# Pacing of the embedding-row gathers on the GpSimd queue

A Trainium2 kernel in raw Bass, reviewed for correctness before it was run.

## The reference

~~~python
import numpy as np
import jax
import jax.numpy as jnp
def _softmax(x, axis=-1):
    return jax.nn.softmax(x, axis=axis)
def _gelu(x):
    return jax.nn.gelu(x, approximate=True)
def _silu(x):
    return jax.nn.silu(x)
def _sigmoid(x):
    return jax.nn.sigmoid(x)
def _layernorm(x, axis=-1, eps=1e-05):
    m = jnp.mean(x, axis=axis, keepdims=True)
    v = jnp.var(x, axis=axis, keepdims=True)
    return (x - m) / jnp.sqrt(v + eps)
def _scatter_add(tgt, idx, src, axis=0):
    return tgt.at[idx].add(src)
def _segment_sum(src, seg, n):
    return jax.ops.segment_sum(src, seg, n)
kernel_name = 'mk_dlrm_tower_d1_rec_r8_b32020'
def setup_inputs(seed: int=0):
    np.random.seed(seed)
    _w = jnp.asarray
    def _rec_inputs():
        import jax
        import jax.numpy as jnp
        _tk = jax.random.key(seed)
        ids = jnp.stack([jax.random.randint(jax.random.fold_in(_tk, 200 + f), (512,), 0, v, jnp.int32) for f, v in enumerate([1000, 125000, 1000, 12500, 12500, 12500, 1000, 12500, 1000, 1250, 125000, 1250, 1250, 1000, 1000, 1250, 1000, 1250, 125000, 1000, 1250, 1000, 12500, 1000, 1000, 1000])], axis=1)
        tbl_0 = 0.05 * jax.random.normal(jax.random.fold_in(_tk, 500 + 0), (1000, 64), jnp.float32)
        tbl_1 = 0.05 * jax.random.normal(jax.random.fold_in(_tk, 500 + 1), (125000, 64), jnp.float32)
        tbl_2 = 0.05 * jax.random.normal(jax.random.fold_in(_tk, 500 + 2), (1000, 64), jnp.float32)
        tbl_3 = 0.05 * jax.random.normal(jax.random.fold_in(_tk, 500 + 3), (12500, 64), jnp.float32)
        tbl_4 = 0.05 * jax.random.normal(jax.random.fold_in(_tk, 500 + 4), (12500, 64), jnp.float32)
        tbl_5 = 0.05 * jax.random.normal(jax.random.fold_in(_tk, 500 + 5), (12500, 64), jnp.float32)
        tbl_6 = 0.05 * jax.random.normal(jax.random.fold_in(_tk, 500 + 6), (1000, 64), jnp.float32)
        tbl_7 = 0.05 * jax.random.normal(jax.random.fold_in(_tk, 500 + 7), (12500, 64), jnp.float32)
        tbl_8 = 0.05 * jax.random.normal(jax.random.fold_in(_tk, 500 + 8), (1000, 64), jnp.float32)
        tbl_9 = 0.05 * jax.random.normal(jax.random.fold_in(_tk, 500 + 9), (1250, 64), jnp.float32)
        tbl_10 = 0.05 * jax.random.normal(jax.random.fold_in(_tk, 500 + 10), (125000, 64), jnp.float32)
        tbl_11 = 0.05 * jax.random.normal(jax.random.fold_in(_tk, 500 + 11), (1250, 64), jnp.float32)
        tbl_12 = 0.05 * jax.random.normal(jax.random.fold_in(_tk, 500 + 12), (1250, 64), jnp.float32)
        tbl_13 = 0.05 * jax.random.normal(jax.random.fold_in(_tk, 500 + 13), (1000, 64), jnp.float32)
        tbl_14 = 0.05 * jax.random.normal(jax.random.fold_in(_tk, 500 + 14), (1000, 64), jnp.float32)
        tbl_15 = 0.05 * jax.random.normal(jax.random.fold_in(_tk, 500 + 15), (1250, 64), jnp.float32)
        tbl_16 = 0.05 * jax.random.normal(jax.random.fold_in(_tk, 500 + 16), (1000, 64), jnp.float32)
        tbl_17 = 0.05 * jax.random.normal(jax.random.fold_in(_tk, 500 + 17), (1250, 64), jnp.float32)
        tbl_18 = 0.05 * jax.random.normal(jax.random.fold_in(_tk, 500 + 18), (125000, 64), jnp.float32)
        tbl_19 = 0.05 * jax.random.normal(jax.random.fold_in(_tk, 500 + 19), (1000, 64), jnp.float32)
        tbl_20 = 0.05 * jax.random.normal(jax.random.fold_in(_tk, 500 + 20), (1250, 64), jnp.float32)
        tbl_21 = 0.05 * jax.random.normal(jax.random.fold_in(_tk, 500 + 21), (1000, 64), jnp.float32)
        tbl_22 = 0.05 * jax.random.normal(jax.random.fold_in(_tk, 500 + 22), (12500, 64), jnp.float32)
        tbl_23 = 0.05 * jax.random.normal(jax.random.fold_in(_tk, 500 + 23), (1000, 64), jnp.float32)
        tbl_24 = 0.05 * jax.random.normal(jax.random.fold_in(_tk, 500 + 24), (1000, 64), jnp.float32)
        tbl_25 = 0.05 * jax.random.normal(jax.random.fold_in(_tk, 500 + 25), (1000, 64), jnp.float32)
        _rk = jax.random.fold_in(_tk, 7)
        r_dense_t = 7.22013e-05 + 1.00017 * jax.random.normal(jax.random.fold_in(_rk, 101), (512, 256), jnp.float32)
        W_top1 = 0.0360844 * jax.random.normal(jax.random.fold_in(_tk, 801), (768, 512), jnp.float32)
        W_top2 = 0.0441942 * jax.random.normal(jax.random.fold_in(_tk, 802), (512, 256), jnp.float32)
        W_top3 = 0.0625 * jax.random.normal(jax.random.fold_in(_tk, 803), (256, 1), jnp.float32)
        b_top1 = jnp.zeros((512,), jnp.float32)
        b_top2 = jnp.zeros((256,), jnp.float32)
        return (r_dense_t, ids, tbl_0, tbl_1, tbl_2, tbl_3, tbl_4, tbl_5, tbl_6, tbl_7, tbl_8, tbl_9, tbl_10, tbl_11, tbl_12, tbl_13, tbl_14, tbl_15, tbl_16, tbl_17, tbl_18, tbl_19, tbl_20, tbl_21, tbl_22, tbl_23, tbl_24, tbl_25, W_top1, b_top1, W_top2, b_top2, W_top3)
    r_dense_t, ids, tbl_0, tbl_1, tbl_2, tbl_3, tbl_4, tbl_5, tbl_6, tbl_7, tbl_8, tbl_9, tbl_10, tbl_11, tbl_12, tbl_13, tbl_14, tbl_15, tbl_16, tbl_17, tbl_18, tbl_19, tbl_20, tbl_21, tbl_22, tbl_23, tbl_24, tbl_25, W_top1, b_top1, W_top2, b_top2, W_top3 = _rec_inputs()
    def _L0_rec_setup():
        import jax, jax.numpy as jnp
        import numpy as np
        EPS = 1e-05
        NI = 33
        TRIL_I, TRIL_J = np.tril_indices(NI, k=-1)
        def layer_norm(x, g, b):
            m = jnp.mean(x, axis=-1, keepdims=True)
            v = jnp.mean(jnp.square(x - m), axis=-1, keepdims=True)
            return (x - m) * jax.lax.rsqrt(v + EPS) * g + b
        key = jax.random.key(seed)
        ks = jax.random.split(key, 8)
        B, D_DENSE, N_SP, D_SP = (4096, 256, 26, 64)
        E, PROJ, MAXD, NFLAT = (128, 32, 512, 528)
        dense_t = jax.random.normal(ks[0], (B, D_DENSE), dtype=jnp.float32)
        sparse_t = jax.random.normal(ks[1], (B, N_SP, D_SP), dtype=jnp.float32)
        Wd = jax.random.normal(ks[2], (E, D_DENSE), dtype=jnp.float32) / np.sqrt(D_DENSE)
        Ws = jax.random.normal(ks[3], (E, D_SP), dtype=jnp.float32) / np.sqrt(D_SP)
        Wsi = jax.random.normal(ks[4], (PROJ, N_SP), dtype=jnp.float32) / np.sqrt(N_SP)
        Wl = jax.random.normal(ks[5], (MAXD, NFLAT), dtype=jnp.float32) / np.sqrt(NFLAT)
        gd = jnp.ones((E,), jnp.float32)
        bd = jnp.zeros((E,), jnp.float32)
        gs = jnp.ones((E,), jnp.float32)
        bs = jnp.zeros((E,), jnp.float32)
        gsi = jnp.ones((PROJ,), jnp.float32)
        bsi = jnp.zeros((PROJ,), jnp.float32)
        gl = jnp.ones((MAXD,), jnp.float32)
        bl = jnp.zeros((MAXD,), jnp.float32)
        return {'dense_t': dense_t, 'sparse_t': sparse_t, 'Wd': Wd, 'gd': gd, 'bd': bd, 'Ws': Ws, 'gs': gs, 'bs': bs, 'Wsi': Wsi, 'gsi': gsi, 'bsi': bsi, 'Wl': Wl, 'gl': gl, 'bl': bl, 'dims_in_use': 384}
    _L0_rec_all = _L0_rec_setup()
    _L0_rec_in = {k: v for k, v in _L0_rec_all.items() if k in ('Wd', 'gd', 'bd', 'Ws', 'gs', 'bs', 'Wsi', 'gsi', 'bsi', 'Wl', 'gl', 'bl')}
    del _L0_rec_all
    return {'r_dense_t': r_dense_t, 'ids': ids, 'tbl_0': tbl_0, 'tbl_1': tbl_1, 'tbl_2': tbl_2, 'tbl_3': tbl_3, 'tbl_4': tbl_4, 'tbl_5': tbl_5, 'tbl_6': tbl_6, 'tbl_7': tbl_7, 'tbl_8': tbl_8, 'tbl_9': tbl_9, 'tbl_10': tbl_10, 'tbl_11': tbl_11, 'tbl_12': tbl_12, 'tbl_13': tbl_13, 'tbl_14': tbl_14, 'tbl_15': tbl_15, 'tbl_16': tbl_16, 'tbl_17': tbl_17, 'tbl_18': tbl_18, 'tbl_19': tbl_19, 'tbl_20': tbl_20, 'tbl_21': tbl_21, 'tbl_22': tbl_22, 'tbl_23': tbl_23, 'tbl_24': tbl_24, 'tbl_25': tbl_25, 'W_top1': W_top1, 'b_top1': b_top1, 'W_top2': W_top2, 'b_top2': b_top2, 'W_top3': W_top3, 'L0_rec_Wd': _L0_rec_in['Wd'], 'L0_rec_gd': _L0_rec_in['gd'], 'L0_rec_bd': _L0_rec_in['bd'], 'L0_rec_Ws': _L0_rec_in['Ws'], 'L0_rec_gs': _L0_rec_in['gs'], 'L0_rec_bs': _L0_rec_in['bs'], 'L0_rec_Wsi': _L0_rec_in['Wsi'], 'L0_rec_gsi': _L0_rec_in['gsi'], 'L0_rec_bsi': _L0_rec_in['bsi'], 'L0_rec_Wl': _L0_rec_in['Wl'], 'L0_rec_gl': _L0_rec_in['gl'], 'L0_rec_bl': _L0_rec_in['bl']}
def reference(r_dense_t, ids, tbl_0, tbl_1, tbl_2, tbl_3, tbl_4, tbl_5, tbl_6, tbl_7, tbl_8, tbl_9, tbl_10, tbl_11, tbl_12, tbl_13, tbl_14, tbl_15, tbl_16, tbl_17, tbl_18, tbl_19, tbl_20, tbl_21, tbl_22, tbl_23, tbl_24, tbl_25, W_top1, b_top1, W_top2, b_top2, W_top3, L0_rec_Wd, L0_rec_gd, L0_rec_bd, L0_rec_Ws, L0_rec_gs, L0_rec_bs, L0_rec_Wsi, L0_rec_gsi, L0_rec_bsi, L0_rec_Wl, L0_rec_gl, L0_rec_bl):
    import jax
    import jax.numpy as jnp
    def _L0_rec_ref(dense_t, sparse_t, Wd, gd, bd, Ws, gs, bs, Wsi, gsi, bsi, Wl, gl, bl, dims_in_use):
        import jax, jax.numpy as jnp
        import numpy as np
        EPS = 1e-05
        NI = 33
        TRIL_I, TRIL_J = np.tril_indices(NI, k=-1)
        def layer_norm(x, g, b):
            m = jnp.mean(x, axis=-1, keepdims=True)
            v = jnp.mean(jnp.square(x - m), axis=-1, keepdims=True)
            return (x - m) * jax.lax.rsqrt(v + EPS) * g + b
        x = layer_norm(dense_t @ Wd.T, gd, bd)
        y = layer_norm(jnp.einsum('bnd,ed->bne', sparse_t, Ws), gs, bs)
        y = jnp.einsum('bne,pn->bep', y, Wsi)
        y = layer_norm(y, gsi, bsi)
        y = jnp.swapaxes(y, 1, 2)
        T = jnp.concatenate([x[:, None, :], y], axis=1)
        Z = jnp.einsum('bnd,bmd->bnm', T, T)
        Zflat = Z[:, TRIL_I, TRIL_J]
        out = layer_norm(Zflat @ Wl.T, gl, bl)
        maxd = out.shape[-1]
        mask = (jnp.arange(maxd) < dims_in_use).astype(out.dtype)
        return out * mask
    e = jnp.stack([tbl_0[ids[:, 0]], tbl_1[ids[:, 1]], tbl_2[ids[:, 2]], tbl_3[ids[:, 3]], tbl_4[ids[:, 4]], tbl_5[ids[:, 5]], tbl_6[ids[:, 6]], tbl_7[ids[:, 7]], tbl_8[ids[:, 8]], tbl_9[ids[:, 9]], tbl_10[ids[:, 10]], tbl_11[ids[:, 11]], tbl_12[ids[:, 12]], tbl_13[ids[:, 13]], tbl_14[ids[:, 14]], tbl_15[ids[:, 15]], tbl_16[ids[:, 16]], tbl_17[ids[:, 17]], tbl_18[ids[:, 18]], tbl_19[ids[:, 19]], tbl_20[ids[:, 20]], tbl_21[ids[:, 21]], tbl_22[ids[:, 22]], tbl_23[ids[:, 23]], tbl_24[ids[:, 24]], tbl_25[ids[:, 25]]], axis=1)
    z = _L0_rec_ref(r_dense_t, e, L0_rec_Wd, L0_rec_gd, L0_rec_bd, L0_rec_Ws, L0_rec_gs, L0_rec_bs, L0_rec_Wsi, L0_rec_gsi, L0_rec_bsi, L0_rec_Wl, L0_rec_gl, L0_rec_bl, 384)
    z = z.reshape(z.shape[0], -1)
    h = jnp.concatenate([z, r_dense_t], axis=1)
    h = jnp.maximum(h @ W_top1 + b_top1, 0.0)
    h = jnp.maximum(h @ W_top2 + b_top2, 0.0)
    y = h @ W_top3
    return y
_drawn_inputs = setup_inputs
def setup_inputs(seed=0):
    import zlib
    import numpy as np
    out = dict(_drawn_inputs(seed))
    spreads = {'b_top1': (0.0, 0.1),
     'b_top2': (0.0, 0.1),
     'L0_rec_gd': (1.0, 0.6),
     'L0_rec_bd': (0.0, 0.8),
     'L0_rec_gs': (1.0, 0.6),
     'L0_rec_bs': (0.0, 0.1),
     'L0_rec_gsi': (1.0, 0.2),
     'L0_rec_bsi': (0.0, 0.1),
     'L0_rec_gl': (1.0, 0.2),
     'L0_rec_bl': (0.0, 0.1)}
    factors = {}
    for name, (base, spread) in spreads.items():
        noise = np.random.default_rng([zlib.crc32(name.encode()), seed]).standard_normal(out[name].shape)
        drawn = base * np.exp(spread * noise) if base else spread * noise
        out[name] = jnp.asarray(drawn.astype(out[name].dtype))
    for name, factor in factors.items():
        out[name] = (out[name] * factor).astype(out[name].dtype)
    return out
~~~

## The kernel before

This version passed the check below.

Parts that the change does not touch are left out, as marked.

~~~python
from contextlib import ExitStack
import numpy as np
import concourse.bass as bass
from concourse import mybir
ALU = mybir.AluOpType
ACT = mybir.ActivationFunctionType
AX = mybir.AxisListType
F32 = mybir.dt.float32
I32 = mybir.dt.int32
P = 128
VOCAB = [1000, 125000, 1000, 12500, 12500, 12500, 1000, 12500, 1000, 1250, 125000, 1250, 1250, 1000,
         1000, 1250, 1000, 1250, 125000, 1000, 1250, 1000, 12500, 1000, 1000, 1000]
NF = len(VOCAB)
D = 64
EW = 128
PR = 32
B = 512
CHUNKS = B // P
HALF = P // 2
TILES = HALF * NF // P
QUARTERS = 4
QB = HALF // QUARTERS
SLOTS = CHUNKS * QUARTERS
SPAN = 6
MAXD = 512
USED = 384
DENSE = 256
H1 = 512
H2 = 256
BANDS = 8
BAND = PR // BANDS
MOMENTS = PR + 2
KU = USED // P
KD = DENSE // P
EPS = 1e-5
def pair_pieces():
    homes = ((0, 0), (1, 0), (2, 0), (3, 0), (4, 0), (3, 80), (2, 96), (1, 112))
    pieces = []
    for band, (t, row) in enumerate(homes):
        pair = BAND * BAND * band
        pieces.append((t, row, band, pair, PR * BAND - pair))
    return pieces
PIECES = pair_pieces()
KZ = 5
SUMS = 64
TALL = SUMS + MOMENTS
MOVES = 16 * (len(PIECES) + 1)
FIRST_READS = [PIECES[band] for band in (0, 1, 7, 2, 6, 3, 5, 4)]
LAST_BY_SP = [PIECES[band] for band in (0, 1, 6, 3, 4)]
LAST_BY_ACT = [PIECES[band] for band in (7, 2, 5)]
def first_sample(t):
    return P * t // NF
def tiles_of(q):
    end = [-(-(q1 + 1) * QB * NF // P) for q1 in range(QUARTERS)]
    begin = end[q - 1] if q else 0
    return begin, end[q] - begin
def mix_parts(q):
    parts = []
    for t in range(TILES):
        lo = max(q * QB, first_sample(t))
        hi = min((q + 1) * QB, (P * (t + 1) - 1) // NF + 1)
        if lo < hi:
            parts.append((t, lo - first_sample(t), lo - q * QB, hi - lo))
    return parts
PACK = {}
for _name, _width in (("eye", P), ("ws", EW), ("wsi", PR), ("gs", 1), ("gd", 1), ("bd", 1),
                      ("gl", USED // P), ("bl", USED // P), ("b1", H1 // P), ("b2", H2 // P), ("w3", H2 // P)):
    _at = max([end for _, end in PACK.values()], default=0)
    PACK[_name] = (_at, _at + _width)
PACKED = max(end for _, end in PACK.values())
PAIR_PACK = {}
for _name, _width in (("gsi_p", KZ), ("gsi_c", KZ), ("bsi_p", KZ), ("bsi_c", KZ), ("gsi_m", 1), ("is_p", KZ * MOMENTS),
                      ("is_c", KZ * MOMENTS)):
    _at = max([end for _, end in PAIR_PACK.values()], default=0)
    PAIR_PACK[_name] = (_at, _at + _width)
PAIR_COLUMNS = max(end for _, end in PAIR_PACK.values())
def tower(nc, table, ids, small, row_w, owner, dense_t, wd_t, pairs, wl, w1, w2, z_dram, s_dram, out):
    with ExitStack() as ctx:
        def sb(name, shape, dt=F32):
            return ctx.enter_context(nc.sbuf_tensor(name, shape, dt))
        def psum(name, shape):
            return ctx.enter_context(nc.psum_tensor(name, shape, F32))
        def sem(name):
            return ctx.enter_context(nc.semaphore(name))
        turn_ps = psum("turn_ps", [P, 512])
        quad_ps = psum("quad_ps", [P, 512])
        mix_ps = psum("mix_ps", [P, 512])
        dots_ps = psum("dots_ps", [P, 512])
        proj_ps = psum("proj_ps", [P, 2, 512])
        o_ps = psum("o_ps", [P, 512])
        o_turn_ps = psum("o_turn_ps", [P, 512])
        dense_ps = [o_ps[:], o_turn_ps[:], o_ps[:], o_turn_ps[:]]
        x_ps = dots_ps
        xsum_ps = dots_ps
        moment_ps = o_ps[0:TALL, :]
        h1_early_ps = [o_turn_ps, o_turn_ps, quad_ps]
        h1_last_ps = [mix_ps[:, 0:P], turn_ps[:, 0:P], proj_ps[:, 0, 0:P], proj_ps[:, 1, 0:P]]
        h2_early_ps = h1_early_ps
        h2_last_ps = [o_ps[:, 0:P], o_turn_ps[:, 0:P]]
        y_early_ps = quad_ps
        y_last_ps = dots_ps[0:1, 0:P]
        proj_last_ps = [turn_ps[:], quad_ps[:]]
        ids_sb = sb("ids_sb", [P, 2, CHUNKS * TILES * 2], I32)
        rows_sb = sb("rows_sb", [P, CHUNKS * TILES * 2], I32)
        e_rows = sb("e_rows", [P, CHUNKS, TILES, 2 * D])
        e_unit = sb("e_unit", [P, TILES, 2 * D])
        e_cols = sb("e_cols", [P, 2, 4 * P])
        e_prod = sb("e_prod", [P, 4 * 2, D])
        var_n = sb("var_n", [P, 8])
        std_n = sb("std_n", [P, 8])
        rstd_n = sb("rstd_n", [P, 8])
        f_sb = sb("f_sb", [P, 2, 2, 512])
        y_sq = sb("y_sq", [P, 2 * QB, PR])
        var_p = sb("var_p", [P, 2 * QB])
        std_p = sb("std_p", [P, 2 * QB])
        rstd_p = sb("rstd_p", [P, 2 * QB])
        feats = sb("feats", [P, 2, 2 * QB, PR + 2])
        z_mine = sb("z_mine", [P, CHUNKS, PR + 1, PR])
        z_pairs = sb("z_pairs", [P, CHUNKS, KZ, 4, PR])
        small_sb = sb("small_sb", [P, PACKED])
        eye_sb, ws_sb, wsi_sb, gs_sb, gd_sb, bd_sb, gl_sb, bl_sb, b1_sb, b2_sb, w3_sb = (
            small_sb[:, begin:end] for begin, end in PACK.values())
        pairs_sb = sb("pairs_sb", [P, PAIR_COLUMNS])
        gsi_p, gsi_c, bsi_p, bsi_c, gsi_m, is_p, is_c = (pairs_sb[:, begin:end] for begin, end in PAIR_PACK.values())
        wl_gain = sb("wl_gain", [P, KZ])
        wl_bias = sb("wl_bias", [P, KZ])
        pick_p = sb("pick_p", [P, KZ, MOMENTS])
        pick_c = sb("pick_c", [P, KZ, MOMENTS])
        pick = sb("pick", [P, KZ, TALL])
        one_w = sb("one_w", [P, KZ])
        moment_w = sb("moment_w", [P, MAXD])
        moment_mean = sb("moment_mean", [P, 1])
        ones = sb("ones", [P, P])
        eps = sb("eps", [P, 1])
        mixw_sb = sb("mixw_sb", [P, TILES, SPAN, PR])
        row_w_sb = sb("row_w_sb", [P, TILES, PR])
        row_w_mean = sb("row_w_mean", [P, TILES])
        owner_sb = sb("owner_sb", [P, TILES, SPAN])
        wsi_mean = sb("wsi_mean", [NF, 1])
        wsi_c = sb("wsi_c", [NF, PR])
        ws_mean = sb("ws_mean", [D, 1])
        ws_c = sb("ws_c", [D, EW])
        ws_rows = sb("ws_rows", [EW, 2, D])
        ws_grows = sb("ws_grows", [EW, D])
        gram = sb("gram", [P, P])
        proj_w = sb("proj_w", [P, EW])
        dense_sb = sb("dense_sb", [P, KD, B])
        wd_sb = sb("wd_sb", [P, KD, EW])
        wd_mean = sb("wd_mean", [P, KD])
        wd_c = sb("wd_c", [P, KD, EW])
        x_sq = sb("x_sq", [P, B])
        x_std = sb("x_std", [P, B])
        x_rstd = sb("x_rstd", [P, B])
        x_unit = sb("x_unit", [P, B])
        x_sb = sb("x_sb", [P, B])
        wl_sb = sb("wl_sb", [P, KZ, MAXD])
        wl_mean = sb("wl_mean", [P, KZ])
        w1_sb = sb("w1_sb", [P, KU + KD, H1])
        w2_sb = sb("w2_sb", [P, H1 // P, H2])
        o_sq = sb("o_sq", [P, MAXD])
        o_var = sb("o_var", [P, 1])
        o_std = sb("o_std", [P, 1])
        o_rstd = sb("o_rstd", [P, 1])
        o_unit = sb("o_unit", [P, USED])
        o_sb = sb("o_sb", [P, KU, B])
        h1_dense = sb("h1_dense", [P, H1 // P, B])
        h1_sb = sb("h1_sb", [P, H1 // P, B])
        h2_sb = sb("h2_sb", [P, H2 // P, B])
        y_out = sb("y_out", [1, B])
        ids_in, small_in, mixw_in, dense_in = sem("ids_in"), sem("small_in"), sem("mixw_in"), sem("dense_in")
        w1_in, wl_in, w2_in, out_done = sem("w1_in"), sem("wl_in"), sem("w2_in"), sem("out_done")
        pairs_in, w1_dense_in = sem("pairs_in"), sem("w1_dense_in")
        gathered = [[sem(f"gathered{chunk}_{q}") for q in range(QUARTERS)] for chunk in range(CHUNKS)]
        rows_ready = sem("rows_ready")
        consts = sem("consts")
        prep_dve, prep_pe, prep_act = sem("prep_dve"), sem("prep_pe"), sem("prep_act")
        turned, cols_ready, quad_done, var_ready, std_ready, unit_ready = (
            sem(n) for n in ("turned", "cols_ready", "quad_done", "var_ready", "std_ready", "unit_ready"))
        mixed, f_ready, projected, sq_ready, ssq_ready, stdp_ready = (
            sem(n) for n in ("mixed", "f_ready", "projected", "sq_ready", "ssq_ready", "stdp_ready"))
        y_ready, x_placed, dotted, z_saved, z_moved = (
            sem(n) for n in ("y_ready", "x_placed", "dotted", "z_saved", "z_moved"))
        z_last_in = [sem(f"z_last_in{t}") for t in range(KZ)]
        z_last_out, s_last_out = sem("z_last_out"), sem("s_last_out")
        chain = sem("chain")
        prod_done, rstdn_done, rstdp_done = (sem(n) for n in ("prod_done", "rstdn_done", "rstdp_done"))
        xsum_done, xsum_saved, pick_ready, moment_done, moment_saved, moment_ready = (
            sem(n) for n in ("xsum_done", "xsum_saved", "pick_ready", "moment_done", "moment_saved", "moment_ready"))
        o_done, osq_done, ostd_done, orstd_done, o_scaled, o_turned, o_saved, x_ready = (
            sem(n) for n in ("o_done", "osq_done", "ostd_done", "orstd_done", "o_scaled", "o_turned",
                             "o_saved", "x_ready"))
        wl_summed, z_out = sem("wl_summed"), sem("z_out")
        dense_done, dense_saved, wl_mean_ready, wl_ready, o_saved_dve = (
            sem(n) for n in ("dense_done", "dense_saved", "wl_mean_ready", "wl_ready", "o_saved_dve"))
        h1_done, h1_ready, h2_done, h2_ready, h2_ready_dve, top_done, y_done = (
            sem(n) for n in ("h1_done", "h1_ready", "h2_done", "h2_ready", "h2_ready_dve", "top_done", "y_done"))
        early_done, early_added, h1_early_ready, h2_early_done, h2_early_ready, top_early_done, y_early_done = (
            sem(n) for n in ("early_done", "early_added", "h1_early_ready", "h2_early_done", "h2_early_ready",
                             "top_early_done", "y_early_done"))
        block = ctx.enter_context(nc.Block())
        def place(s):
            return s // QUARTERS, s % QUARTERS
        def wait(eng, semaphore, count):
            if not isinstance(count, int) or count > 0:
                eng.wait_ge(semaphore, count)
        def is_last(chunk):
            return isinstance(chunk, int) and chunk == CHUNKS - 1
        def at_end(chunk):
            return chunk >= CHUNKS - 2
        def o_turned_to(chunk, j):
            if at_end(chunk) and j == KU - 1:
                return dots_ps[:, 0:P]
            return o_turn_ps[:, P * j:P * (j + 1)]
        def proj_of(s, ab):
            return proj_last_ps[ab] if s == SLOTS - 1 else proj_ps[:, ab, :]
        def samples(chunk):
            return slice(P * chunk, P * (chunk + 1))
        def read_piece(eng, chunk, piece, semaphore):
            t, row, band, pair, number = piece
            eng.dma_start(z_pairs[row:row + number, chunk, t, :, :],
                          z_dram[chunk, band, :, :].rearrange("(k p) (c g) -> (p c) k g", k=4, g=PR)[pair:pair + number, :, :]
                          ).then_inc(semaphore, 16)
        def read_moments(eng, chunk, semaphore):
            eng.dma_start(z_pairs[SUMS:SUMS + PR, chunk, KZ - 1, :, :], s_dram[chunk, :, :].rearrange("(k p) g -> p k g", k=4)
                          ).then_inc(semaphore, 16)
        @block.sync
        def _(sp):
            sp.dma_start(ids_sb[:], ids).then_inc(ids_in, 16)
            sp.dma_start(small_sb[:], small).then_inc(small_in, 16)
            sp.dma_start(wd_sb[:], wd_t).then_inc(dense_in, 16)
            sp.dma_start(dense_sb[:], dense_t).then_inc(dense_in, 16)
            sp.dma_start(w1_sb[:, KU:KU + KD, :], w1[:, KU:KU + KD, :]).then_inc(w1_dense_in, 16)
            sp.dma_start(row_w_sb[:], row_w).then_inc(mixw_in, 16)
            sp.dma_start(owner_sb[:], owner).then_inc(mixw_in, 16)
            sp.dma_start(pairs_sb[:], pairs).then_inc(pairs_in, 16)
            for q in range(3):
                sp.wait_ge(gathered[0][q], 32 * tiles_of(q)[1])
                begin, end = q * KZ // 3, (q + 1) * KZ // 3
                sp.dma_start(wl_sb[:, begin:end, :], wl[:, begin:end, :]).then_inc(wl_in, 16)
            sp.wait_ge(gathered[0][3], 32 * tiles_of(3)[1])
            sp.dma_start(w1_sb[:, 0:KU, :], w1[:, 0:KU, :]).then_inc(w1_in, 16)
            sp.dma_start(w2_sb[:], w2).then_inc(w2_in, 16)
            def write_z(chunk):
                sp.wait_ge(z_saved, chunk * QUARTERS + QUARTERS)
                mine = z_mine[:, bass.ds(chunk, 1), :, :]
                sp.dma_start(z_dram[bass.ds(chunk, 1), :, :, :].rearrange("s b p n -> p (s b) n"),
                             mine[:, :, 1:PR + 1, :].rearrange("p s (b c) g -> p (s b) (c g)", b=BANDS)).then_inc(z_out, 16)
                sp.dma_start(s_dram[bass.ds(chunk, 1), :, :].rearrange("s p g -> p (s g)"),
                             mine[:, :, 0, :].rearrange("p s g -> p (s g)")).then_inc(z_out, 16)
                sp.wait_ge(z_out, chunk * 32 + 32)
            def read_z(chunk):
                for piece in FIRST_READS:
                    read_piece(sp, chunk, piece, z_moved)
                read_moments(sp, chunk, z_moved)
            for chunk in range(CHUNKS - 1):
                write_z(chunk)
                read_z(chunk)
            last = CHUNKS - 1
            sp.wait_ge(z_saved, SLOTS)
            sp.dma_start(z_dram[last, :, :, :].rearrange("b p n -> p b n"),
                         z_mine[:, last, 1:PR + 1, :].rearrange("p (b c) g -> p b (c g)", b=BANDS)).then_inc(z_last_out, 16)
            sp.dma_start(s_dram[last, :, :], z_mine[:, last, 0, :]).then_inc(s_last_out, 16)
            sp.wait_ge(z_last_out, 16)
            for piece in LAST_BY_SP:
                read_piece(sp, last, piece, z_last_in[piece[0]])
            sp.wait_ge(s_last_out, 16)
            read_moments(sp, last, z_last_in[KZ - 1])
            sp.wait_ge(y_early_done, 1)
            sp.wait_ge(y_done, 1)
            sp.dma_start(out, y_out[:]).then_inc(out_done, 16)
            sp.wait_ge(out_done, 16)
        @block.gpsimd
        def _(pool):
            pool.memset(ones[:], 1.0).then_inc(consts, 1)
            pool.memset(eps[:], EPS).then_inc(consts, 1)
            pool.memset(gram[:], 0.0).then_inc(consts, 1)
            pool.memset(proj_w[:], 0.0).then_inc(consts, 1)
            pool.memset(feats[:, :, :, 0], 1.0).then_inc(consts, 1)
            pool.wait_ge(rows_ready, 1)
            def after_round(i):
                if i >= 2:
                    pool.wait_ge(dotted, i - 1)
                elif i >= 0:
                    pool.wait_ge(mixed, i + 1)
                    pool.wait_ge(gathered[0][i + 1], 32 * tiles_of(i + 1)[1])
            for chunk in range(CHUNKS):
                for q in range(QUARTERS):
                    after_round(chunk * QUARTERS + q - 2)
                    t0, nt = tiles_of(q)
                    for t in range(t0, t0 + nt):
                        for ab in range(2):
                            col = (chunk * TILES + t) * 2 + ab
                            pool.indirect_dma_start(
                                out=e_rows[:, chunk, t, D * ab:D * (ab + 1)], out_offset=None, in_=table,
                                in_offset=bass.IndirectOffsetOnAxis(ap=rows_sb[:, col:col + 1], axis=0),
                            ).then_inc(gathered[chunk][q], 16)
        @block.tensor
        def _(pe):
            pe.wait_ge(small_in, 16)
            pe.wait_ge(consts, 5)
            pe.wait_ge(prep_dve, 2)
            pe.matmul(quad_ps[:, 0:PR], ones[0:NF, :], wsi_c[:], start=True, stop=True).then_inc(prep_pe, 1)
            pe.transpose(turn_ps[:, 0:D], ws_c[:], eye_sb[0:D, 0:D]).then_inc(prep_pe, 1)
            pe.wait_ge(prep_act, 2)
            pe.matmul(mix_ps[:, 0:D], ws_rows[:].rearrange("p a d -> p (a d)"), ws_rows[:, 0, :], start=True,
                      stop=True).then_inc(prep_pe, 1)
            pe.wait_ge(prep_act, 3)
            pe.transpose(o_turn_ps[0:D, 0:EW], ws_grows[:], eye_sb).then_inc(prep_pe, 1)
            pe.wait_ge(dense_in, 32)
            pe.wait_ge(prep_dve, 3)
            for j in range(KD):
                mm = pe.matmul(x_ps[:], wd_c[:, j, :], dense_sb[:, j, :], start=(j == 0), stop=(j == KD - 1))
            mm.then_inc(prep_pe, 1)
            def top_dense(j):
                if j >= 2:
                    pe.wait_ge(dense_saved, j - 1)
                for c in range(KD):
                    mm = pe.matmul(dense_ps[j], w1_sb[:, KU + c, P * j:P * (j + 1)], dense_sb[:, c, :],
                                   start=(c == 0), stop=(c == KD - 1))
                mm.then_inc(dense_done, 1)
            pe.wait_ge(w1_dense_in, 16)
            top_dense(0)
            pe.wait_ge(prep_act, 6)
            pe.matmul(proj_ps[:, 1, :], ones[:], x_sq[:], start=True, stop=True).then_inc(prep_pe, 1)
            def sum_x():
                pe.wait_ge(x_ready, 1)
                pe.matmul(xsum_ps[:], ones[:], x_sb[:], start=True, stop=True).then_inc(xsum_done, 1)
            def weigh_moments(first, number):
                pe.wait_ge(wl_in, 16 * 3)
                pe.wait_ge(pick_ready, 1)
                pe.wait_ge(dense_saved, H1 // P)
                for c in range(first, first + number):
                    mm = pe.matmul(moment_ps, pick[:, c, :], wl_sb[:, c, :], start=(c == 0), stop=(c == KZ - 1))
                if first + number == KZ:
                    mm.then_inc(moment_done, 1)
            def turn(s):
                chunk, q = place(s)
                t0, nt = tiles_of(q)
                pe.wait_ge(gathered[chunk][q], 32 * nt)
                wait(pe, cols_ready, s)
                for t in range(nt):
                    mm = pe.transpose(turn_ps[:, P * t:P * (t + 1)], e_rows[:, chunk, t0 + t, :], eye_sb)
                mm.then_inc(turned, 1)
            def mix(s):
                _, q = place(s)
                pe.wait_ge(unit_ready, s + 1)
                wait(pe, f_ready, 2 * s)
                for n, (t, lo, at, number) in enumerate(mix_parts(q)):
                    mm = pe.matmul(mix_ps[:, PR * at:PR * (at + number)], e_unit[:, t, :],
                                   mixw_sb[:, t, lo:lo + number, :].rearrange("k b p -> k (b p)"),
                                   start=(n == 0), stop=(n == len(mix_parts(q)) - 1), skip_group_check=True)
                mm.then_inc(mixed, 1)
            def quad(s):
                _, q = place(s)
                _, nt = tiles_of(q)
                pe.wait_ge(cols_ready, s + 1)
                wait(pe, var_ready, s)
                for t in range(nt):
                    mm = pe.matmul(quad_ps[:, P * t:P * (t + 1)], e_cols[:, q % 2, P * t:P * (t + 1)], gram[:],
                                   start=True, stop=True)
                mm.then_inc(quad_done, 1)
            def dots(s):
                _, q = place(s)
                if s == 0:
                    pe.wait_ge(xsum_saved, 1)
                pe.wait_ge(y_ready, 2 * s + 2)
                pe.wait_ge(x_placed, s + 1)
                wait(pe, z_saved, s)
                for g in range(2 * QB // 4):
                    for k in range(4):
                        f = feats[:, q % 2, 4 * g + k, :]
                        mm = pe.matmul(dots_ps[PR * k:PR * (k + 1), (PR + 1) * g:(PR + 1) * (g + 1)], f[:, 2:PR + 2],
                                       f[:, 0:PR + 1], start=True, stop=True)
                mm.then_inc(dotted, 1)
            def project(s, ab):
                _, q = place(s)
                if s < SLOTS - 1:
                    wait(pe, y_ready, 2 * s - 1 + ab)
                pe.wait_ge(f_ready, 2 * s + ab + 1)
                pe.matmul(proj_of(s, ab), proj_w[:], f_sb[:, q % 2, ab, :], start=True,
                          stop=True).then_inc(projected, 1)
            def linear(chunk, part=range(KZ)):
                pe.wait_ge(wl_ready, KZ)
                pe.wait_ge(moment_ready, 1)
                wait(pe, o_scaled, chunk)
                if not is_last(chunk):
                    pe.wait_ge(z_moved, chunk * MOVES + MOVES)
                for c in part:
                    if is_last(chunk):
                        pe.wait_ge(z_last_in[c], 16 * 2 if c else 16)
                    tall = TALL if c == KZ - 1 else P
                    mm = pe.matmul(o_ps[:], z_pairs[0:tall, chunk, c, :, :].rearrange("p k g -> p (k g)"),
                                   wl_sb[0:tall, c, :], start=(c == 0), stop=(c == KZ - 1))
                    if c == KZ - 1:
                        mm.then_inc(o_done, 1)
            def turn_o(chunk):
                pe.wait_ge(o_scaled, chunk + 1)
                wait(pe, o_saved, chunk)
                wait(pe, h2_early_ready, min(chunk, CHUNKS - 2))
                if at_end(chunk):
                    pe.wait_ge(z_saved, SLOTS)
                    wait(pe, o_saved_dve, chunk - CHUNKS + 2)
                for j in range(KU):
                    mm = pe.transpose(o_turned_to(chunk, j), o_unit[:, P * j:P * (j + 1)], eye_sb)
                mm.then_inc(o_turned, 1)
            def o_is_saved(chunk):
                pe.wait_ge(w1_in, 16)
                pe.wait_ge(o_saved, chunk + 1)
                if at_end(chunk):
                    pe.wait_ge(o_saved_dve, chunk - CHUNKS + 3)
            def top_1_early(chunk, part):
                o_is_saved(chunk)
                for j in part:
                    for c in range(KU):
                        mm = pe.matmul(h1_early_ps[chunk][:, P * j:P * (j + 1)], w1_sb[:, c, P * j:P * (j + 1)],
                                       o_sb[:, c, samples(chunk)], start=(c == 0), stop=(c == KU - 1))
                    if j == H1 // P - 1:
                        mm.then_inc(early_done, 1)
            def top_2_early(chunk, part):
                pe.wait_ge(w2_in, 16)
                pe.wait_ge(h1_early_ready, chunk + 1)
                for c in part:
                    for j in range(H2 // P):
                        mm = pe.matmul(h2_early_ps[chunk][:, P * j:P * (j + 1)], w2_sb[:, c, P * j:P * (j + 1)],
                                       h1_sb[:, c, samples(chunk)], start=(c == 0 and j == 0),
                                       stop=(c == H1 // P - 1), skip_group_check=True)
                    if c == H1 // P - 1:
                        mm.then_inc(h2_early_done, 1)
            def dense_last():
                for j in range(H1 // P):
                    pe.matmul(h1_last_ps[j], eye_sb, h1_dense[:, j, samples(CHUNKS - 1)], start=True, stop=False)
            def top_1_last():
                o_is_saved(CHUNKS - 1)
                for j in range(H1 // P):
                    for c in range(KU):
                        mm = pe.matmul(h1_last_ps[j], w1_sb[:, c, P * j:P * (j + 1)], o_sb[:, c, samples(CHUNKS - 1)],
                                       start=False, stop=(c == KU - 1))
                    mm.then_inc(h1_done, 1)
            def top_2_last():
                for c in range(H1 // P):
                    pe.wait_ge(h1_ready, c + 1)
                    for j in range(H2 // P):
                        mm = pe.matmul(h2_last_ps[j], w2_sb[:, c, P * j:P * (j + 1)], h1_sb[:, c, samples(CHUNKS - 1)],
                                       start=(c == 0), stop=(c == H1 // P - 1))
                        if c == H1 // P - 1:
                            mm.then_inc(h2_done, 1)
            def top_3(to, first, number):
                at = slice(P * first, P * (first + number))
                for c in range(H2 // P):
                    mm = pe.matmul(to, w3_sb[:, c:c + 1], h2_sb[:, c, at], start=(c == 0), stop=(c == H2 // P - 1))
                return mm
            for i in range(SLOTS - 1):
                turn(i)
                if i >= 1:
                    project(i - 1, 0)
                quad(i)
                if i >= 1:
                    project(i - 1, 1)
                if i == 3:
                    top_dense(3)
                if i in (7, 11):
                    linear(i // 4 - 1, range(0, 1))
                if i in (8, 12):
                    turn_o(i // 4 - 2)
                if i in (9, 13):
                    top_1_early(i // 4 - 2, range(2, 3))
                if i in (10, 14):
                    top_2_early(i // 4 - 2, range(0, 2))
                mix(i)
                if i == 1:
                    sum_x()
                if i < 2:
                    top_dense(i + 1)
                if i == 3:
                    weigh_moments(0, 3)
                if i == 4:
                    weigh_moments(3, KZ - 3)
                if i in (7, 11):
                    linear(i // 4 - 1, range(1, KZ))
                if i in (8, 12):
                    top_1_early(i // 4 - 2, range(0, 2))
                if i in (9, 13):
                    top_1_early(i // 4 - 2, range(3, 4))
                if i in (10, 14):
                    top_2_early(i // 4 - 2, range(2, 4))
                if i >= 2:
                    dots(i - 2)
            last = SLOTS - 1
            turn(last)
            project(last - 1, 0)
            quad(last)
            project(last - 1, 1)
            dots(last - 2)
            linear(CHUNKS - 2, range(0, 1))
            mix(last)
            linear(CHUNKS - 2, range(1, 2))
            project(last, 0)
# ... lines 498 to 516 left out
        def _(act):
# ... lines 518 to 521 left out
            for half in range(2):
                for ab in range(2):
                    last = act.copy(f_sb[D:P, half, ab, :].rearrange("p (b q) -> p b q", q=PR),
                                    quad_ps[D:P, 0:PR].unsqueeze(1).to_broadcast([P - D, QB, PR]))
            last.then_inc(prep_act, 1)
# ... lines 527 to 543 left out
            save_dense(0)
            def square(s, ab):
                wait(act, ssq_ready, 2 * (s - 1) + ab + 1)
                act.wait_ge(projected, 2 * s + ab + 1)
                act.activation(y_sq[:, QB * ab:QB * (ab + 1), :].rearrange("p b q -> p (b q)"),
                               proj_of(s, ab), ACT.Square).then_inc(sq_ready, 1)
            def save_cols(s):
                _, q = place(s)
                _, nt = tiles_of(q)
                act.wait_ge(turned, s + 1)
                wait(act, quad_done, s - 1)
                act.copy(e_cols[:, q % 2, 0:P * nt], turn_ps[:, 0:P * nt]).then_inc(cols_ready, 1)
            def save_f(s):
                _, q = place(s)
                act.wait_ge(mixed, s + 1)
                wait(act, projected, 2 * s - 2)
                for ab in range(2):
                    act.copy(f_sb[0:D, q % 2, ab, :], mix_ps[D * ab:D * (ab + 1), :]).then_inc(f_ready, 1)
            def root_n(s):
                act.wait_ge(var_ready, s + 1)
# ... lines 564 to 567 left out
            def place_x(s):
# ... lines 569 to 571 left out
                x = x_sb[:].rearrange("p (s k q a i) -> p s k q a i", s=CHUNKS, k=4, q=QUARTERS, a=2)
                for ab in range(2):
                    src = x[:, bass.ds(chunk, 1), :, q, ab, :].rearrange("p s k i -> p (s i) k")
                    last = act.copy(feats[:, q % 2, QB * ab:QB * (ab + 1), 1].rearrange("p (i k) -> p i k", k=4), src)
                last.then_inc(x_placed, 1)
            def save_z(s):
# ... lines 578 to 693 left out
        def _(dve):
# ... lines 695 to 715 left out
            for q in range(QUARTERS):
                t0, nt = tiles_of(q)
                wide = [P, nt, SPAN, PR]
                dve.tensor_tensor(mixw_sb[:, t0:t0 + nt, :, :], row_w_sb[:, t0:t0 + nt, :].unsqueeze(2).to_broadcast(wide),
                                  owner_sb[:, t0:t0 + nt, :].unsqueeze(3).to_broadcast(wide), ALU.mult)
            def norm_x():
                dve.wait_ge(prep_act, 7)
                link(dve.reciprocal(x_rstd[:], x_std[:]))
                link(dve.tensor_tensor(x_unit[:], x_ps[:], x_rstd[:], ALU.mult))
                dve.tensor_scalar(x_sb[:], x_unit[:], gd_sb[:, 0:1], bd_sb[:, 0:1], ALU.mult,
                                  ALU.add).then_inc(x_ready, 1)
            def variance_p(s, ab):
                wait(dve, stdp_ready, s)
                dve.wait_ge(sq_ready, 2 * s + ab + 1)
                dve.tensor_reduce(var_p[:, QB * ab:QB * (ab + 1)], y_sq[:, QB * ab:QB * (ab + 1), :], AX.X,
                                  ALU.add).then_inc(ssq_ready, 1)
            def variance_n(s):
                chunk, q = place(s)
                t0, nt = tiles_of(q)
                dve.wait_ge(quad_done, s + 1)
                wait(dve, std_ready, s)
                dve.wait_ge(gathered[chunk][q], 32 * nt)
                dve.tensor_tensor(e_prod[:, 0:2 * nt, :].rearrange("p a d -> p (a d)"), quad_ps[:, 0:P * nt],
                                  e_rows[:, chunk, t0:t0 + nt, :].rearrange("p t d -> p (t d)"), ALU.mult).then_inc(prod_done, 1)
                dve.wait_ge(prod_done, s + 1)
                dve.tensor_reduce(var_n[:, 0:2 * nt], e_prod[:, 0:2 * nt, :], AX.X, ALU.add).then_inc(var_ready, 1)
# ... lines 742 to 744 left out
            def norm_p(s):
# ... lines 746 to 748 left out
                wait(dve, dotted, s - 1)
                for ab in range(2):
                    dve.tensor_tensor(feats[:, q % 2, QB * ab:QB * (ab + 1), 2:PR + 2],
                                      proj_of(s, ab).rearrange("p (b q) -> p b q", q=PR),
                                      rstd_p[:, QB * ab:QB * (ab + 1)].unsqueeze(2).to_broadcast(wide),
                                      ALU.mult).then_inc(y_ready, 1)
            def norm_n(s):
                chunk, q = place(s)
                t0, nt = tiles_of(q)
                dve.wait_ge(std_ready, s + 1)
                dve.reciprocal(rstd_n[:], std_n[:]).then_inc(rstdn_done, 1)
                dve.wait_ge(rstdn_done, s + 1)
                wait(dve, mixed, s - QUARTERS + 1 + (q < QUARTERS - 1))
                dve.tensor_tensor(e_unit[:, t0:t0 + nt, :].rearrange("p t (a d) -> p (t a) d", d=D),
                                  e_rows[:, chunk, t0:t0 + nt, :].rearrange("p t (a d) -> p (t a) d", d=D),
                                  rstd_n[:, 0:2 * nt].unsqueeze(2).to_broadcast([P, 2 * nt, D]),
                                  ALU.mult).then_inc(unit_ready, 1)
# ... lines 766 to 853 left out
def kernel(**inputs):
# ... lines 855 to 918 left out
    args = [nc.dram_tensor(f"{name}_dram", v.shape, mybir.dt.from_np(v.dtype), kind="ExternalInput").ap()
            for name, v in arrays.items()]
    args.append(nc.dram_tensor("z_dram", (CHUNKS, BANDS, P, BAND * PR), F32).ap())
    args.append(nc.dram_tensor("s_dram", (CHUNKS, P, PR), F32).ap())
    args.append(nc.dram_tensor("out_dram", (1, B), F32, kind="ExternalOutput").ap())
# ... lines 924 to 929 left out
~~~

## The change

The change bounds how many indirect gathers the GpSimd queue keeps outstanding. A list `in_flight` records each issued gather with its semaphore and the count that semaphore reaches when the gather has landed. Once `FLIGHT` (2) gathers are outstanding, the engine waits for the oldest before it issues the next. This replaces the coarse early wait on whole quarters in `after_round` with an even pace across all sixteen quarters.

~~~diff
--- before.py
+++ after.py
@@ -32,8 +32,9 @@
 MOMENTS = PR + 2
 KU = USED // P
 KD = DENSE // P
 EPS = 1e-5
+FLIGHT = 2
 def pair_pieces():
     homes = ((0, 0), (1, 0), (2, 0), (3, 0), (4, 0), (3, 80), (2, 96), (1, 112))
     pieces = []
     for band, (t, row) in enumerate(homes):
@@ -281,20 +282,23 @@
                 if i >= 2:
                     pool.wait_ge(dotted, i - 1)
                 elif i >= 0:
                     pool.wait_ge(mixed, i + 1)
-                    pool.wait_ge(gathered[0][i + 1], 32 * tiles_of(i + 1)[1])
+            in_flight = []
             for chunk in range(CHUNKS):
                 for q in range(QUARTERS):
                     after_round(chunk * QUARTERS + q - 2)
                     t0, nt = tiles_of(q)
                     for t in range(t0, t0 + nt):
                         for ab in range(2):
+                            if len(in_flight) == FLIGHT:
+                                pool.wait_ge(*in_flight.pop(0))
                             col = (chunk * TILES + t) * 2 + ab
                             pool.indirect_dma_start(
                                 out=e_rows[:, chunk, t, D * ab:D * (ab + 1)], out_offset=None, in_=table,
                                 in_offset=bass.IndirectOffsetOnAxis(ap=rows_sb[:, col:col + 1], axis=0),
                             ).then_inc(gathered[chunk][q], 16)
+                            in_flight.append((gathered[chunk][q], 16 * (2 * (t - t0) + ab + 1)))
         @block.tensor
         def _(pe):
             pe.wait_ge(small_in, 16)
             pe.wait_ge(consts, 5)
~~~

## The check

The check is the build for the chip, then a run in the instruction-level simulator with its race detector on. The run must end, and the outputs must be finite and agree with the reference within bounds. The ways it can end:

A. it passes
B. a data race: two accesses to the same memory (SBUF, PSUM or DRAM) that nothing orders, a PSUM bank conflict among them
C. a semaphore race: a wait that different increments can meet, or an increment or clear that is not ordered with a wait and can change what the wait sees
D. deadlock or hang: instructions wait on each other for ever, whether the build finds the cycle, the simulator stops, or the run times out
E. NaN or inf turns up in an output or on the way
F. wrong values: finite, but they differ from the reference by more than the check allows
G. a read of memory that was never written or still holds another tile's data, or an access out of bounds
H. the build refuses the kernel: no space, an operand or instruction that the hardware rules do not allow, or a check of the builder such as low-precision accumulation
I. the chip stops the program with an error

## The review, before the run

**Counts.** `tiles_of` gives 4, 3, 3 and 3 tiles for the four quarters. A quarter therefore issues 8, 6, 6 and 6 gathers, 26 per chunk and 104 in all. Each gather adds 16 to `gathered[chunk][q]`, so the totals are 128, 96, 96 and 96. The existing full waits in `turn`, `variance_n` and the SP loads, `32 * tiles_of(q)[1]`, equal these totals. The recorded target `16 * (2 * (t - t0) + ab + 1)` runs 16, 32, ... up to the same total, so no target is out of reach.

**The new waits, gather by gather.** Call the gathers of chunk 0, quarter 0 g0 to g7. g0 and g1 are issued with no wait. Before g2, the list holds two entries and Pool runs `pool.wait_ge(*in_flight.pop(0))`, which is `gathered[0][0] >= 16`.

At that moment both g0 and g1 are outstanding, and each will add 16 to that same semaphore. The value 16 can come from g0 alone, from g1 alone, or from some of each. Nothing in the code orders g1's completion after g0's, because both are plain issues on one queue. The Trainium skill's page "DMA: Bandwidth & Descriptors" says that up to 16 engines post a gather's increments independently. It also says that DMAs on one queue are not ordered in completion, and that two in-flight DMAs sharing a semaphore can meet each other's waits. It asks for one semaphore per in-flight slot.

The pattern repeats. Before g3 the wait is 32 with g1 and g2 outstanding, and so on. A wait is exact only when the popped gather is the last of its quarter, because its target is then the full total and the next gather uses another semaphore. Of 102 new waits, 15 are of that kind; the other 87 sit below the sum of increments already issued.

**How the rest of the file treats this.** The visible DMA waits sit at a complete total or are separated by other ordering. `wl_in` is awaited at `16 * 3`, and `dense_in` at 32. `z_out` is drained at `chunk * 32 + 32` before more is issued. The last chunk's writes use distinct `z_last_out` and `s_last_out`, and its reads use one semaphore per `z_last_in[t]`. For `z_moved`, the next chunk's reads follow `z_saved`, which comes after PE has passed the previous `linear`. The removed wait, `gathered[0][i + 1]` at `32 * tiles_of(i + 1)[1]`, was also a full total. The new partial waits are the first of their kind in the code shown.

**Data effect.** No consumer relies on the partial waits. `turn` and `variance_n` wait for full totals, so the rows they read have landed. Each gather writes its own slice `e_rows[:, chunk, t, D * ab:D * (ab + 1)]`, which is not reused across chunks. Losing the coarse wait exposes no buffer. Early passage would only let another gather start, so values should stay right; the semaphore discipline is the fault.

**Deadlock.** Each popped entry belongs to a gather already issued, which completes without Pool's help. The `mixed` and `dotted` waits are unchanged and ask only for earlier slots. The two gathers left in the list at the end need no Pool wait because the consumers take the totals. No cycle found.

**Other points.** `rows_sb` is still guarded by `rows_ready`. Indices, shapes, dtypes and `col` are unchanged. No semaphore or buffer is added, so space is unaffected. PSUM use and numerics are untouched.

**Least trusted place.** `in_flight.append((gathered[chunk][q], ...))` with `FLIGHT = 2` deserves the least trust. A depth of one, or alternating semaphores per flight slot, would make each wait unambiguous. The remaining doubt is whether the detector treats gathers on one Pool queue as completing in order; the separate semaphores elsewhere suggest it does not.

Chances: A 0.12, B 0.02, C 0.81, D 0.02, E 0.005, F 0.01, G 0.005, H 0.005, I 0.005.

Forecast: C

## The result

The version failed with a semaphore race.

~~~text
SemaphoreRace: Pool (I-139) waits for semaphore $110 gathered0_0 >= 16, which can be met by Pool (I-133) (incremented it to 16) and also by Pool (I-136) (incremented it to 32): on hardware the wait may pass after either.
~~~

## The repair

A later version passed the same check. Against the failing version:

~~~diff
--- before.py
+++ after.py
@@ -27,19 +27,18 @@
 DENSE = 256
 H1 = 512
 H2 = 256
 BANDS = 8
 BAND = PR // BANDS
 MOMENTS = PR + 2
 KU = USED // P
 KD = DENSE // P
 EPS = 1e-5
-FLIGHT = 2
 def pair_pieces():
     homes = ((0, 0), (1, 0), (2, 0), (3, 0), (4, 0), (3, 80), (2, 96), (1, 112))
     pieces = []
     for band, (t, row) in enumerate(homes):
         pair = BAND * BAND * band
         pieces.append((t, row, band, pair, PR * BAND - pair))
     return pieces
 PIECES = pair_pieces()
 KZ = 5
@@ -165,19 +164,20 @@
         o_unit = sb("o_unit", [P, USED])
         o_sb = sb("o_sb", [P, KU, B])
         h1_dense = sb("h1_dense", [P, H1 // P, B])
         h1_sb = sb("h1_sb", [P, H1 // P, B])
         h2_sb = sb("h2_sb", [P, H2 // P, B])
         y_out = sb("y_out", [1, B])
         ids_in, small_in, mixw_in, dense_in = sem("ids_in"), sem("small_in"), sem("mixw_in"), sem("dense_in")
         w1_in, wl_in, w2_in, out_done = sem("w1_in"), sem("wl_in"), sem("w2_in"), sem("out_done")
         pairs_in, w1_dense_in = sem("pairs_in"), sem("w1_dense_in")
-        gathered = [[sem(f"gathered{chunk}_{q}") for q in range(QUARTERS)] for chunk in range(CHUNKS)]
+        gathered = [[[sem(f"gathered{chunk}_{q}_{ab}") for ab in range(2)] for q in range(QUARTERS)]
+                    for chunk in range(CHUNKS)]
         rows_ready = sem("rows_ready")
         consts = sem("consts")
         prep_dve, prep_pe, prep_act = sem("prep_dve"), sem("prep_pe"), sem("prep_act")
         turned, cols_ready, quad_done, var_ready, std_ready, unit_ready = (
             sem(n) for n in ("turned", "cols_ready", "quad_done", "var_ready", "std_ready", "unit_ready"))
         mixed, f_ready, projected, sq_ready, ssq_ready, stdp_ready = (
             sem(n) for n in ("mixed", "f_ready", "projected", "sq_ready", "ssq_ready", "stdp_ready"))
         y_ready, x_placed, dotted, z_saved, z_moved = (
             sem(n) for n in ("y_ready", "x_placed", "dotted", "z_saved", "z_moved"))
@@ -195,18 +195,21 @@
             sem(n) for n in ("dense_done", "dense_saved", "wl_mean_ready", "wl_ready", "o_saved_dve"))
         h1_done, h1_ready, h2_done, h2_ready, h2_ready_dve, top_done, y_done = (
             sem(n) for n in ("h1_done", "h1_ready", "h2_done", "h2_ready", "h2_ready_dve", "top_done", "y_done"))
         early_done, early_added, h1_early_ready, h2_early_done, h2_early_ready, top_early_done, y_early_done = (
             sem(n) for n in ("early_done", "early_added", "h1_early_ready", "h2_early_done", "h2_early_ready",
                              "top_early_done", "y_early_done"))
         block = ctx.enter_context(nc.Block())
         def place(s):
             return s // QUARTERS, s % QUARTERS
+        def rows_landed(eng, chunk, q):
+            for ab in range(2):
+                eng.wait_ge(gathered[chunk][q][ab], 16 * tiles_of(q)[1])
         def wait(eng, semaphore, count):
             if not isinstance(count, int) or count > 0:
                 eng.wait_ge(semaphore, count)
         def is_last(chunk):
             return isinstance(chunk, int) and chunk == CHUNKS - 1
         def at_end(chunk):
             return chunk >= CHUNKS - 2
         def o_turned_to(chunk, j):
             if at_end(chunk) and j == KU - 1:
@@ -229,22 +232,22 @@
             sp.dma_start(ids_sb[:], ids).then_inc(ids_in, 16)
             sp.dma_start(small_sb[:], small).then_inc(small_in, 16)
             sp.dma_start(wd_sb[:], wd_t).then_inc(dense_in, 16)
             sp.dma_start(dense_sb[:], dense_t).then_inc(dense_in, 16)
             sp.dma_start(w1_sb[:, KU:KU + KD, :], w1[:, KU:KU + KD, :]).then_inc(w1_dense_in, 16)
             sp.dma_start(row_w_sb[:], row_w).then_inc(mixw_in, 16)
             sp.dma_start(owner_sb[:], owner).then_inc(mixw_in, 16)
             sp.dma_start(pairs_sb[:], pairs).then_inc(pairs_in, 16)
             for q in range(3):
-                sp.wait_ge(gathered[0][q], 32 * tiles_of(q)[1])
+                rows_landed(sp, 0, q)
                 begin, end = q * KZ // 3, (q + 1) * KZ // 3
                 sp.dma_start(wl_sb[:, begin:end, :], wl[:, begin:end, :]).then_inc(wl_in, 16)
-            sp.wait_ge(gathered[0][3], 32 * tiles_of(3)[1])
+            rows_landed(sp, 0, 3)
             sp.dma_start(w1_sb[:, 0:KU, :], w1[:, 0:KU, :]).then_inc(w1_in, 16)
             sp.dma_start(w2_sb[:], w2).then_inc(w2_in, 16)
             def write_z(chunk):
                 sp.wait_ge(z_saved, chunk * QUARTERS + QUARTERS)
                 mine = z_mine[:, bass.ds(chunk, 1), :, :]
                 sp.dma_start(z_dram[bass.ds(chunk, 1), :, :, :].rearrange("s b p n -> p (s b) n"),
                              mine[:, :, 1:PR + 1, :].rearrange("p s (b c) g -> p (s b) (c g)", b=BANDS)).then_inc(z_out, 16)
                 sp.dma_start(s_dram[bass.ds(chunk, 1), :, :].rearrange("s p g -> p (s g)"),
                              mine[:, :, 0, :].rearrange("p s g -> p (s g)")).then_inc(z_out, 16)
@@ -277,33 +280,37 @@
             pool.memset(gram[:], 0.0).then_inc(consts, 1)
             pool.memset(proj_w[:], 0.0).then_inc(consts, 1)
             pool.memset(feats[:, :, :, 0], 1.0).then_inc(consts, 1)
             pool.wait_ge(rows_ready, 1)
             def after_round(i):
                 if i >= 2:
                     pool.wait_ge(dotted, i - 1)
                 elif i >= 0:
                     pool.wait_ge(mixed, i + 1)
-            in_flight = []
+            def second_last_landed(s, t, ab):
+                chunk, q = place(s)
+                if t > tiles_of(q)[0]:
+                    pool.wait_ge(gathered[chunk][q][ab], 16 * (t - tiles_of(q)[0]))
+                elif s > 0:
+                    chunk, q = place(s - 1)
+                    pool.wait_ge(gathered[chunk][q][ab], 16 * tiles_of(q)[1])
             for chunk in range(CHUNKS):
                 for q in range(QUARTERS):
                     after_round(chunk * QUARTERS + q - 2)
                     t0, nt = tiles_of(q)
                     for t in range(t0, t0 + nt):
                         for ab in range(2):
-                            if len(in_flight) == FLIGHT:
-                                pool.wait_ge(*in_flight.pop(0))
+                            second_last_landed(chunk * QUARTERS + q, t, ab)
                             col = (chunk * TILES + t) * 2 + ab
                             pool.indirect_dma_start(
                                 out=e_rows[:, chunk, t, D * ab:D * (ab + 1)], out_offset=None, in_=table,
                                 in_offset=bass.IndirectOffsetOnAxis(ap=rows_sb[:, col:col + 1], axis=0),
-                            ).then_inc(gathered[chunk][q], 16)
-                            in_flight.append((gathered[chunk][q], 16 * (2 * (t - t0) + ab + 1)))
+                            ).then_inc(gathered[chunk][q][ab], 16)
         @block.tensor
         def _(pe):
             pe.wait_ge(small_in, 16)
             pe.wait_ge(consts, 5)
             pe.wait_ge(prep_dve, 2)
             pe.matmul(quad_ps[:, 0:PR], ones[0:NF, :], wsi_c[:], start=True, stop=True).then_inc(prep_pe, 1)
             pe.transpose(turn_ps[:, 0:D], ws_c[:], eye_sb[0:D, 0:D]).then_inc(prep_pe, 1)
             pe.wait_ge(prep_act, 2)
             pe.matmul(mix_ps[:, 0:D], ws_rows[:].rearrange("p a d -> p (a d)"), ws_rows[:, 0, :], start=True,
@@ -334,19 +341,19 @@
                 pe.wait_ge(pick_ready, 1)
                 pe.wait_ge(dense_saved, H1 // P)
                 for c in range(first, first + number):
                     mm = pe.matmul(moment_ps, pick[:, c, :], wl_sb[:, c, :], start=(c == 0), stop=(c == KZ - 1))
                 if first + number == KZ:
                     mm.then_inc(moment_done, 1)
             def turn(s):
                 chunk, q = place(s)
                 t0, nt = tiles_of(q)
-                pe.wait_ge(gathered[chunk][q], 32 * nt)
+                rows_landed(pe, chunk, q)
                 wait(pe, cols_ready, s)
                 for t in range(nt):
                     mm = pe.transpose(turn_ps[:, P * t:P * (t + 1)], e_rows[:, chunk, t0 + t, :], eye_sb)
                 mm.then_inc(turned, 1)
             def mix(s):
                 _, q = place(s)
                 pe.wait_ge(unit_ready, s + 1)
                 wait(pe, f_ready, 2 * s)
                 for n, (t, lo, at, number) in enumerate(mix_parts(q)):
@@ -732,19 +739,19 @@
                 wait(dve, stdp_ready, s)
                 dve.wait_ge(sq_ready, 2 * s + ab + 1)
                 dve.tensor_reduce(var_p[:, QB * ab:QB * (ab + 1)], y_sq[:, QB * ab:QB * (ab + 1), :], AX.X,
                                   ALU.add).then_inc(ssq_ready, 1)
             def variance_n(s):
                 chunk, q = place(s)
                 t0, nt = tiles_of(q)
                 dve.wait_ge(quad_done, s + 1)
                 wait(dve, std_ready, s)
-                dve.wait_ge(gathered[chunk][q], 32 * nt)
+                rows_landed(dve, chunk, q)
                 dve.tensor_tensor(e_prod[:, 0:2 * nt, :].rearrange("p a d -> p (a d)"), quad_ps[:, 0:P * nt],
                                   e_rows[:, chunk, t0:t0 + nt, :].rearrange("p t d -> p (t d)"), ALU.mult).then_inc(prod_done, 1)
                 dve.wait_ge(prod_done, s + 1)
                 dve.tensor_reduce(var_n[:, 0:2 * nt], e_prod[:, 0:2 * nt, :], AX.X, ALU.add).then_inc(var_ready, 1)
             def invert_p(s):
                 dve.wait_ge(stdp_ready, s + 1)
                 dve.reciprocal(rstd_p[:], std_p[:]).then_inc(rstdp_done, 1)
             def norm_p(s):
                 _, q = place(s)
~~~

## Which parts matter

Each of these was run through the same check:

- the repair without its part at lines 36 to 36 (from `FLIGHT = 2`) of the failing version: passed the check

## Why

**The fault.** In the failing version all gathers of one quarter add to one semaphore: `.then_inc(gathered[chunk][q], 16)`. The new code keeps two gathers outstanding and waits for the older one with `pool.wait_ge(*in_flight.pop(0))`. The recorded target is `16 * (2 * (t - t0) + ab + 1)`, the running count up to and including that gather. Reading this count as "the older gather has landed" assumes that gathers on the Pool queue complete in order. Nothing in the kernel orders them.

**How the message arises.** In chunk 0, quarter 0, the first two gathers are issued without a wait because `in_flight` holds fewer than `FLIGHT` entries. Before the third, the first entry is popped, and its target is 16 * (0 + 0 + 1) = 16 on `gathered[0][0]`. No other wait on that semaphore asks for 16. The next pops ask for 32, 48 and so on, and SP, PE and DVE ask for 32 * 4 = 128. So the wait in the message, `gathered0_0 >= 16`, is the one before the third gather.

Only two gathers have been issued by then, so I-133 ("incremented it to 16") and I-136 ("incremented it to 32") are those two. Either can supply the first 16, which is what "can be met by" both states.

The pattern is general. Of the 102 waits, 87 have a younger gather outstanding on the same semaphore. Only 15 ask for a quarter's full total, when the last gather of a quarter is popped after the first of the next has been issued on another semaphore.

**What removes it.** The repair splits the semaphore by half-row: `gathered[chunk][q][ab]`, and each gather ends in `.then_inc(gathered[chunk][q][ab], 16)`. `second_last_landed` waits for `16 * (t - tiles_of(q)[0])` on the semaphore of the same `ab`. At that point exactly t - t0 gathers have been issued on that semaphore, so the wait asks for everything issued on it. The one younger gather outstanding belongs to the other `ab`.

At the start of a quarter the wait is `16 * tiles_of(q)[1]` on the previous quarter's semaphore, which is again its full total. Two gathers stay in flight, and every count has one meaning. This cures the fault rather than silencing the check.

`rows_landed` and its calls in SP, PE (`turn`) and DVE (`variance_n`) follow from the split. Each semaphore now ends at 16 * nt, and a consumer must wait for both halves.

**What has nothing to do with it.** With the `FLIGHT = 2` line left in place, the repair passed, so deleting that line is clean-up. The wait that the change took out of `after_round`, `pool.wait_ge(gathered[0][i + 1], 32 * tiles_of(i + 1)[1])`, stays out in the passing version, so its loss alone is not what the check refuses.

**Not settled.** The other parts of the repair were not run singly. Keeping one semaphore per quarter with `FLIGHT = 1` should also make each count unambiguous, at the price of overlap; that is not run. The run stopped at this race and shows no output values for the failing version.

## On a chip

On a chip the wait could pass while both gathers are still landing, so the bound of two would not hold exactly; this rests on the Trainium skill's page "DMA: Bandwidth & Descriptors", by which up to 16 engines post a DMA's increments independently. By the code, the rows should still be right, because `turn` and `variance_n` wait for the full 32 * nt and each gather writes its own slice of `e_rows`. The version before the change let more than two gathers be outstanding and passed the check; whether a looser bound would do harm on a chip is not shown.

## The review in hindsight

The review forecast C and named the reported wait. The step that decided it was asking, at the first pop, what else was outstanding on the same semaphore: "At that moment both g0 and g1 are outstanding, and each will add 16 to that same semaphore." It compared the target 16 with the 32 already issued, instead of trusting the running count as a completion mark.

Its tally of 15 exact waits out of 102 holds. The last gather of a quarter is popped with only the next quarter's first gather beside it, and the final quarter's last gather is never popped.

Separating the data effect from the semaphore fault kept it from choosing F or B. It saw that the consumers wait for full totals, so early passage changes pacing and not the rows.

It also suggested "alternating semaphores per flight slot", which is the shape of the repair that passed. Its remaining doubt, whether the detector takes gathers on one Pool queue as completing in order, is answered by the message: it does not. No real flaw stands out.

## What to carry to other kernels

When a change adds a wait on a DMA semaphore, compare the awaited count with the total that can have been issued on that semaphore, by any engine, while the wait is pending. If more can have been issued, another DMA may supply the count, and issue order on one queue does not settle which. The Trainium skill's page "DMA: Bandwidth & Descriptors" asks for one semaphore per in-flight slot. Here, alternating two semaphores within each quarter kept two gathers in flight and passed.
